# A change to a kernel

A Trainium2 kernel in raw Bass. Each change is traced through the code before it is run; then its result is given, and at the end why.

## The inputs

From the reference program:

~~~python
kernel_name = 'mk_sandwich_d1_jaxref_r8_91a45b'
~~~

The reference program's inputs, by name, type and shape:

~~~text
L0_attn_hidden_states: float32 [4, 512, 512]
L0_attn_q_codes: int32 [512, 4096]
L0_attn_q_scales: float32 [4, 4096]
L0_attn_k_codes: int32 [512, 1024]
L0_attn_k_scales: float32 [4, 1024]
L0_attn_v_codes: int32 [512, 1024]
L0_attn_v_scales: float32 [4, 1024]
L0_attn_o_codes: int32 [4096, 512]
L0_attn_o_scales: float32 [32, 512]
L0_ffn_gate_w: int32 [1376, 512]
L0_ffn_gate_s: float32 [1376]
L0_ffn_up_w: int32 [1376, 512]
L0_ffn_up_s: float32 [1376]
L0_ffn_down_w: int32 [512, 1376]
L0_ffn_down_s: float32 [512]
~~~

## The kernel

This version passes the check below. Parts that the changes do not touch are left out, as marked.

~~~python
from contextlib import ExitStack
import concourse.bass as bass
from concourse import mybir
F32 = mybir.dt.float32
F16 = mybir.dt.float16
I32 = mybir.dt.int32
ALU = mybir.AluOpType
ACT = mybir.ActivationFunctionType
AX = mybir.AxisListType.X
P = 128
NB, S, D = 4, 512, 512
NH, NKV, HD = 32, 8, 128
GS = 128
HG = NH // NKV
KT = D // P
TT = S // P
NT = NB * TT
UNITS = NKV * NB
QW, KW = HG * HD, HD
# ... lines 20 to 28 left out
H_DOWN = 1.0 / 16.0
QK_UP = 16.0
SCORE_SCALE = float(HD) ** -0.5 / (QK_UP * QK_UP)
MASKED = 32768.0
# ... lines 33 to 42 stand in the diff
def sequence(slots):
    return tuple(x for pieces in slots for x in ("O0", "O1", "O2") + pieces + ("O3",))
def made(U, r, h, slots, back=0):
    if h < back:
        U, r, h, slots = U - 1, 1 - r, h + HG, FULL
    names, result = sequence(slots), []
    for piece in slots[h - back]:
        if piece[0] in "KVQ":
            at = names.index(piece)
            upto = [name for name in names[:at + 1] if name[0] in "KVQ"]
            result.append((U + 1, 1 - r, piece, at % 2, pieces_before(U) + len(upto),
                           act_before(U) + sum(map(act_takes, upto))))
    return result
# ... lines 56 to 62 stand in the diff
    return sum(map(act_takes, START)) * (U + 1)
def rope_index(V, piece):
    return (HG + 1) * V + (0 if piece == "K" else 1 + int(piece[1]))
def after(eng, sem, value):
    if isinstance(value, int) and value <= 0:
        return
    eng.wait_ge(sem, value)
def flat(ap):
    return ap.rearrange("p a w -> p (a w)")
def layer(nc, x, w_codes, w_scales, o_codes, o_scales,
          gate_t, gate_s, up_t, up_s, down_t, down_s, cos_t, sin_t, ident_in, mask_in, out):
    ctx = ExitStack()
    with ctx:
        def sem(name):
            return ctx.enter_context(nc.semaphore(name))
        def psum(name, shape):
            return ctx.enter_context(nc.psum_tensor(name, shape, F32))
        def sb(name, shape, dt, where=ctx):
            return where.enter_context(nc.sbuf_tensor(name, shape, dt))
        ps_s = psum("ps_s", [P, 3, 512])
        ps_o = psum("ps_o", [P, 512])
        ps_t = psum("ps_t", [P, 2, 512])
        ps_p = psum("ps_p", [P, 2, 512])
        gu_bank = [ps_s[:, 0, :], ps_s[:, 1, :], ps_s[:, 2, :], ps_o[:, :]]
        row_bank = [ps_t[:, 0, :], ps_t[:, 1, :], ps_o[:, :]]
        y = sb("y", [P, NB, KT, S], F32)
        x_hi = sb("x_hi", [P, KT, NB * S], F16)
        x_lo = sb("x_lo", [P, KT, NB * S], F16)
        ffn_w = sb("ffn_w", [P, 2 * KT * DFF + FT * D], F16)
        gate_w = ffn_w[:, 0:KT * DFF].rearrange("p (k f) -> p k f", k=KT)
        up_w = ffn_w[:, KT * DFF:2 * KT * DFF].rearrange("p (k f) -> p k f", k=KT)
        down_w = ffn_w[:, 2 * KT * DFF:].rearrange("p (k d) -> p k d", k=FT)
# ... lines 95 to 101 stand in the diff
        ve = sb("ve", [P, 4], F32)
        rstd = sb("rstd", [P, 4], F32)
        minus_half = sb("minus_half", [P, 4], F32)
        swap = sb("swap", [P, 2, S], F32)
        rot = sb("rot", [P, 2, S], F32)
        xres, xn = swap, rot
        att = ctx.enter_context(ExitStack())
# ... lines 109 to 119 stand in the diff
        v_lo = sb("v_lo", [P, 2, S], F16, att)
# ... lines 121 to 128 stand in the diff
        sin = sb("sin", [P, S], F32, att)
        mask_f = sb("mask_f", [P, P], F32, att)
        big_id = sb("big_id", [P, P], F16, att)
        mask = sb("mask", [P, P], F16, att)
        neg_max = sb("neg_max", [P, 2, TT], F32, att)
        exp_bias = sb("exp_bias", [P, 2, TT], F32, att)
        exp_sum = sb("exp_sum", [P, 2, TT], F32, att)
        inv_sum = sb("inv_sum", [P, 2, TT], F32, att)
        att.close()
        silu = sb("silu", [P, 2, S], F32)
        hid = sb("hid", [P, 2, S], F32)
# ... lines 140 to 145 stand in the diff
        table_in = sem("table_in")
        w_in = [sem("w_in0"), sem("w_in1")]
        o_in = [sem("o_in0"), sem("o_in1")]
        ffn_in = sem("ffn_in")
        sc_in = sem("sc_in")
# ... lines 151 to 153 left out
        sp_passed = sem("sp_passed")
        half_set = sem("half_set")
        y_zero = sem("y_zero")
        sc_cv = sem("sc_cv")
# ... lines 158 to 166 left out
        w_prod = sem("w_prod")
# ... lines 168 to 172 left out
        piece_dve = sem("piece_dve")
        sin_done = sem("sin_done")
        rot_sum = sem("rot_sum")
        rot_hi = sem("rot_hi")
        rot_lo = sem("rot_lo")
        s_ps = sem("s_ps")
        max_done = sem("max_done")
        bias_done = sem("bias_done")
# ... lines 181 to 189 stand in the diff
        o_ps = sem("o_ps")
        o_add = sem("o_add")
        y_ps = sem("y_ps")
        m_step = sem("m_step")
# ... lines 194 to 212 left out
        def w_product(n):
            return prob[:, n % 2, 0:GW] if isinstance(n, int) and n < KT else w_val[:, :]
        block = ctx.enter_context(nc.Block())
        @block.sync
        def _(sp):
            def load_x(b):
                sp.dma_start(xs[:, b * TT:(b + 1) * TT, :],
                             x[b].rearrange("(t p) d -> p t d", p=P)).then_inc(x_in[b], 16)
            def load_w(n, buf):
                after(sp, w_prod, n - 1)
                sp.sem_inc(sp_passed)
                G, k = (n >> 2) & (NKV - 1), n & (KT - 1)
                sp.dma_start(w_code[:, buf, :],
                             w_codes[bass.ds(G, 1), bass.ds(k * P, P), :].rearrange("a p w -> p (a w)")
                             ).then_inc(w_in[buf], 16)
                sp.dma_start(w_scale[:, buf, :],
                             w_scales[bass.ds(G, 1), bass.ds(k, 1), :].rearrange("a k w -> (a k) w").to_broadcast([P, GW])
                             ).then_inc(w_in[buf], 16)
            def load_o(m, buf):
                after(sp, o_cent, m - 1)
                sp.sem_inc(sp_passed)
                H = m & (NH - 1)
                sp.dma_start(o_code[:, buf, :], o_codes[bass.ds(H * P, P), :]).then_inc(o_in[buf], 16)
            for i in range(TT):
                sp.dma_start(xs[:, i, :], x[0, i * P:(i + 1) * P, :]).then_inc(x0_in[i], 16)
            load_w(0, 0)
            sp.dma_start(ident[:, :], ident_in).then_inc(const_in, 16)
            load_w(1, 1)
            load_w(2, 0)
            load_w(3, 1)
            load_x(1)
            for t, src in ((cos, cos_t), (sin, sin_t), (mask_f, mask_in)):
                sp.dma_start(t[:, :], src).then_inc(table_in, 16)
            load_x(2)
            load_x(3)
            sp.dma_start(wo_scale[:, :, :], o_scales).then_inc(table_in, 16)
            for m in range(2):
                load_o(m, m)
            load_w(4, 0)
            load_w(5, 1)
            for m in range(2, 5):
# ... lines 254 to 272 stand in the diff
                        load_res((c + 1) * TT + i)
                for i in range(TT):
                    t = c * TT + i
                    sp.wait_ge(out_rdy, t + 1)
                    sp.dma_start(out[t // TT, (t % TT) * P:(t % TT + 1) * P, :], z[:, i, :]).then_inc(out_dma[i], 16)
            for i in range(TT):
                sp.wait_ge(out_dma[i], 16 * NB)
        @block.gpsimd
        def _(pool):
# ... lines 282 to 286 left out
            def dequant_w(n, buf):
                pool.wait_ge(w_in[buf], 32 * ((n >> 1) + 1))
                after(pool, w_lod, n)
                pool.sem_inc(pool_passed)
                pool.tensor_scalar(w_val[:, :], w_code[:, buf, :], -8.0, 1.0, ALU.add, ALU.mult).then_inc(w_cent, 1)
                pool.wait_ge(w_cent, n - KT + 1)
                pool.tensor_tensor(w_val[:, :], w_val[:, :], w_scale[:, buf, :], ALU.mult).then_inc(w_prod, 1)
            def rotate(V, vpar, piece, acted, taken):
# ... lines 295 to 297 left out
                pool.wait_ge(piece_dve, taken)
                pool.wait_ge(sin_done, rope_index(V, piece) + 1)
                pool.tensor_tensor(rot[:, buf, :], rot[:, buf, :], swap[:, buf, :], ALU.add).then_inc(rot_sum, 1)
            def normalise(n, hp):
                pool.wait_ge(inv_done, n + 1)
                pool.sem_inc(pool_passed)
                for group in GROUPS:
                    for i in group:
                        a = P_AT[i]
                        t = prob[:, hp, a:a + (i + 1) * P]
                        pool.tensor_scalar(t, t, inv_sum[:, hp, i:i + 1], P_UP, ALU.mult, ALU.mult).then_inc(norm_done, 1)
# ... lines 309 to 330 left out
            def unit(U, r, slots, last=False, first=False):
                for h in range(HG):
                    if not (first and h == 0):
                        for V, vpar, piece, bank, taken, acted in made(U, r, h, slots, 1):
                            if piece != "V":
                                rotate(V, vpar, piece, acted, taken)
                    if not (last and h == HG - 1):
                        normalise(U * HG + h + 1, (h + 1) % 2)
                    if last and h:
                        power(2 * h - 1)
                    if last:
                        power(2 * h)
                    if h == 1 and not last:
                        dequant_w(U + 5, (r + 1) % 2)
# ... lines 345 to 360 left out
        def _(act):
            def w_high(n):
                act.wait_ge(w_prod, n + 1)
                act.activation(flat(w_hi[:, bass.ds(n & (2 * KT - 1), 1), :]), w_product(n), ACT.Copy,
                               scale=W_UP).then_inc(w_hid, 1)
            def o_centre(m, buf):
                act.wait_ge(o_in[buf], 16 * ((m >> 1) + 1))
                act.activation(flat(wo[:, bass.ds(m & (2 * HG - 1), 1), :]), o_code[:, buf, :], ACT.Copy,
                               bias=-8.0).then_inc(o_cent, 1)
            def xt_high(b):
                for t in range(b * TT, (b + 1) * TT):
                    act.wait_ge(xt_ps, t + 1)
                    act.activation(x_hi[:, :, t * P:(t + 1) * P],
                                   row_bank[t % 3].rearrange("p (k c) -> p k c", k=KT),
                                   ACT.Copy, scale=X_UP).then_inc(xt_hi, 1)
            def rope_high(V, vpar, piece):
                buf = rope_index(vpar, piece) % 2
                if piece == "K":
                    dst = k_hi[:, vpar, :]
                    after(act, s_ps, (V - 1) * HG * NG)
                else:
                    dst = q_hi[:, int(piece[1]), :]
                    after(act, s_ps, ((V - 1) * HG + int(piece[1]) + 1) * NG)
                act.wait_ge(rot_sum, rope_index(V, piece) + 1)
                act.activation(dst, rot[:, buf, :], ACT.Copy).then_inc(rot_hi, 1)
            def take(V, vpar, piece, bank, n):
                act.wait_ge(piece_ps, n + 1)
                if piece == "V":
                    after(act, ot_ps, (V - 1) * HG)
                    act.activation(v_hi[:, vpar, :], ps_p[:, bank, :], ACT.Copy,
                                   scale=1.0 / (X_UP * W_UP)).then_inc(piece_act, 1)
                else:
                    buf = rope_index(vpar, piece) % 2
                    after(act, rot_sum, rope_index(V, piece) - 1)
                    act.activation(swap[0:64, buf, :], ps_p[64:128, bank, :], ACT.Copy).then_inc(piece_act, 1)
                    act.activation(swap[64:128, buf, :], ps_p[0:64, bank, :], ACT.Copy).then_inc(piece_act, 1)
            def start_piece(j):
                take(0, 0, START[j], j % 2, j)
            def start_rope(j):
# ... lines 400 to 406 stand in the diff
                        w = (i + 1) * P
# ... lines 408 to 421 stand in the diff
                act.activation(ot_hi[:, hp, :], ps_o[:, :], ACT.Copy, scale=O_UP / P_UP).then_inc(ot_hid, 1)
            def rows_out(t, bank):
                act.wait_ge(y_ps, t + 1)
                act.activation(rows_of(t), bank.rearrange("p (k c) -> p k c", k=KT), ACT.Copy).then_inc(y_read, 1)
            def xn_high(t, bank):
                act.wait_ge(m_xt, t + 1)
                act.activation(x_hi[:, :, t * P:(t + 1) * P], bank.rearrange("p (k c) -> p k c", k=KT),
                               ACT.Copy, scale=X_UP).then_inc(m_xhi, 1)
            act.wait_ge(const_in, 16)
            act.activation(big_id[:, :], ident[:, :], ACT.Copy, scale=MASKED).then_inc(mask_set, 1)
            w_high(0)
            xt_high(0)
            for n in range(1, KT):
# ... lines 435 to 444 left out
            act.activation(mask[:, :], mask_f[:, :], ACT.Copy, scale=-MASKED).then_inc(mask_set, 1)
            act.mul(wo_scale[:, :, :], wo_scale[:, :, :], 1.0 / O_UP).then_inc(sc_cv, 1)
# ... lines 447 to 451 left out
            xt_high(3)
            exps(0, 0)
            start_piece(5)
            start_rope(4)
# ... lines 456 to 477 stand in the diff
                                rope_high(V, vpar, piece)
                    else:
                        start_rope(5)
                    if not (last and h == HG - 1):
                        exps(n + 1, (h + 1) % 2)
                    for V, vpar, piece, bank, taken, acted in made(U, r, h, slots):
                        take(V, vpar, piece, bank, taken - 1)
                    for piece in slots[h]:
# ... lines 486 to 492 stand in the diff
                for r in range(2):
                    unit(2 * p + r, r, FULL)
# ... lines 495 to 502 stand in the diff
                rows = P if f < FT - 1 else FLAST
                act.wait_ge(hid_done, j + 1)
                after(act, d_ps, c * TT)
                act.activation(h_hi[0:rows, f, :], hid[0:rows, j % 2, :], ACT.Copy).then_inc(h_hid, 1)
            for c in range(NB):
                for f in range(FT):
                    j = c * FT + f
                    rows = P if f < FT - 1 else FLAST
                    if c + 1 < NB and f in (0, 2, 4, 6):
                        rows_out((c + 1) * TT + f // 2, ps_t[:, 0, :])
                    if c + 1 < NB and f in (4, 6, 8, 10):
                        xn_high((c + 1) * TT + (f - 4) // 2, ps_t[:, 1, :])
                    act.wait_ge(g_ps, j + 1)
                    after(act, hid_done, j - 1)
# ... lines 517 to 522 left out
        def _(pe):
            pe.wait_ge(const_in, 16)
            def xt(b):
                for t in range(b * TT, (b + 1) * TT):
                    pe.wait_ge(ln_done, t + 1)
                    after(pe, xt_lo, t - 2)
                    for k in range(KT):
                        mm = pe.transpose(row_bank[t % 3][:, k * P:(k + 1) * P], xs[:, t, k * P:(k + 1) * P], ident[:, :])
                    mm.then_inc(xt_ps, 1)
            def by_half(weights):
                return weights.rearrange("p (g k) w -> p g k w", g=2)
            def project(V, batch, piece, bank):
# ... lines 535 to 537 left out
                for k in range(KT):
# ... lines 539 to 544 left out
                    mm = pe.matmul(ps_p[:, bank, :], wl, xh, start=False, stop=(k == KT - 1))
                mm.then_inc(piece_ps, 1)
            def project_v(V, batch, bank):
                half = (V >> 2) & 1
                x0 = batch * S
                a = QW + KW
                for k in range(KT):
                    wh, wl = (flat(by_half(part)[:, bass.ds(half, 1), k, a:a + HD]) for part in (w_hi, w_lo))
                    for i in range(TT):
                        o = ps_p[:, bank, i * HD:(i + 1) * HD]
                        xh, xl = (part[:, k, x0 + i * P:x0 + (i + 1) * P] for part in (x_hi, x_lo))
                        pe.matmul(o, xh, wh, start=(k == 0 and i == 0), stop=False)
                        pe.matmul(o, xh, wl, start=False, stop=False)
                        mm = pe.matmul(o, xl, wh, start=False, stop=(k == KT - 1 and i == TT - 1))
                mm.then_inc(piece_ps, 1)
            def output(U, h, hp, nt, bank):
                w = flat(by_half(wo)[:, bass.ds((U >> 2) & 1, 1), h, nt * P:(nt + 1) * P])
                pe.matmul(ps_p[:, bank, :], w, ot_hi[:, hp, :], start=True, stop=False)
                pe.matmul(ps_p[:, bank, :], w, ot_lo[:, hp, :], start=False, stop=True).then_inc(o_ps, 1)
            def scores(n, U, upar, h, g):
                if g == 0:
                    pe.wait_ge(rot_lo, rope_index(U, f"Q{h}") + 1)
                    after(pe, exp_done, n * TT)
                for i in GROUPS[g]:
                    bank, col = S_AT[i]
                    w = (i + 1) * P
                    o = ps_s[:, bank, col:col + w]
                    qh, ql = q_hi[:, h, i * P:(i + 1) * P], q_lo[:, h, i * P:(i + 1) * P]
                    pe.matmul(o, qh, k_hi[:, upar, 0:w], start=True, stop=False)
                    pe.matmul(o, qh, k_lo[:, upar, 0:w], start=False, stop=False)
                    pe.matmul(o, ql, k_hi[:, upar, 0:w], start=False, stop=False)
# ... lines 576 to 601 stand in the diff
                    mm = pe.transpose(bank[:, k * P:(k + 1) * P],
                                      y[:, t // TT, k, (t % TT) * P:(t % TT + 1) * P], ident[:, :])
                mm.then_inc(y_ps, 1)
            def turn_xn(t, bank):
                pe.wait_ge(m_xn, t + 1)
                for k in range(KT):
                    mm = pe.transpose(bank[:, k * P:(k + 1) * P], xn[:, t % 2, k * P:(k + 1) * P], ident[:, :])
                mm.then_inc(m_xt, 1)
            def start_piece(j):
                after(pe, piece_dve, j - 1)
                if j == 0:
                    pe.wait_ge(xt_lo, TT)
                (project_v(0, 0, j % 2) if START[j] == "V" else project(0, 0, START[j], j % 2))
# ... lines 615 to 623 left out
            for g in range(NG):
                scores(0, 0, 0, 0, g)
            xt(3)
            start_piece(5)
            def unit(U, b, slots, last=False, first=False):
                r = b % 2
# ... lines 630 to 637 stand in the diff
                        outs, pieces = outs_before(U), pieces_before(U)
                    else:
                        outs = outs_before(U) + sum(q[0] == "O" for q in names[:idx - 1])
                        pieces = pieces_before(U) + sum(q[0] in "KVQ" for q in names[:idx - 1])
                    if ahead[0] == "O":
                        after(pe, o_add, outs)
                    elif ahead[0] == "Y":
                        pe.wait_ge(y_read, int(ahead[1]) + 1)
                    elif ahead[0] == "X":
                        pe.wait_ge(m_xlo, int(ahead[1]) + 1)
                    else:
# ... lines 649 to 664 stand in the diff
                    more = not (last and h == HG - 1)
                    nxt = (n + 1, U, r, h + 1) if h < HG - 1 else (n + 1, U + 1, (r + 1) % 2, 0)
                    if more:
# ... lines 668 to 682 stand in the diff
                        bank = ps_p[:, idx % 2, :]
                        if piece[0] == "Y":
                            turn_y(int(piece[1]), bank)
                        elif piece[0] == "X":
                            turn_xn(int(piece[1]), bank)
                        else:
                            if b == NB - 1 and piece == START[0]:
                                pe.wait_ge(w_lod, U + 5)
                            if piece == "V":
                                project_v(U + 1, (b + 1) % NB, idx % 2)
                            else:
# ... lines 694 to 700 stand in the diff
                for i in range(NB):
# ... lines 702 to 720 stand in the diff
                    j = c * FT + f
                    rows = P if f < FT - 1 else FLAST
                    if f == 0:
                        pe.wait_ge(m_xlo, (c + 1) * TT)
                    if c + 1 < NB and f in (0, 2, 4, 6):
                        t = (c + 1) * TT + f // 2
                        pe.wait_ge(y_read, t)
                        if t == (NB - 1) * TT:
                            pe.wait_ge(o_add, outs)
                        turn_y(t, ps_t[:, 0, :])
                    if c + 1 < NB and f in (4, 6, 8, 10):
                        t = (c + 1) * TT + (f - 4) // 2
                        pe.wait_ge(m_xlo, t)
                        turn_xn(t, ps_t[:, 1, :])
                    after(pe, silu_done, j - 1)
                    after(pe, hid_done, j - 1)
                    for w, bank, done in ((gate_w, 2 * (j % 2), g_ps), (up_w, 2 * (j % 2) + 1, u_ps)):
                        o = gu_bank[bank][0:rows, :]
                        for k in range(KT):
                            wk = w[:, k, f * P:f * P + rows]
                            pe.matmul(o, wk, x_hi[:, k, c * S:(c + 1) * S], start=(k == 0), stop=False)
                            mm = pe.matmul(o, wk, x_lo[:, k, c * S:(c + 1) * S], start=False, stop=(k == KT - 1))
                        mm.then_inc(done, 1)
                for i in range(TT):
                    t = c * TT + i
                    after(pe, z_done, t - 1)
                    if t < 2:
                        pe.wait_ge(o_add, outs)
                    for f in range(FT):
# ... lines 750 to 754 left out
                        mm = pe.matmul(ps_p[:, t % 2, :], h_lo[0:rows, f, i * P:(i + 1) * P], w,
                                       start=False, stop=(f == FT - 1))
                    mm.then_inc(d_ps, 1)
        @block.vector
        def _(dve):
            def w_low(n):
                dve.wait_ge(w_hid, n + 1)
                at = bass.ds(n & (2 * KT - 1), 1)
                dve.scalar_tensor_tensor(flat(w_lo[:, at, :]), w_product(n), W_UP, flat(w_hi[:, at, :]),
                                         ALU.mult, ALU.subtract).then_inc(w_lod, 1)
            def dequant(n):
                dve.wait_ge(w_in[n % 2], 32 * (n // 2 + 1))
                after(dve, w_lod, n - 1)
                dve.scalar_tensor_tensor(w_product(n), w_code[:, n % 2, :], -8.0, w_scale[:, n % 2, :],
                                         ALU.add, ALU.mult).then_inc(w_prod, 1)
# ... lines 770 to 778 left out
            def norm_rows(b):
                dve.wait_ge(ln_rstd, b + 1)
                for i in range(TT):
                    t = b * TT + i
                    dve.tensor_scalar(xs[:, t, :], xs[:, t, :], mv[:, i, 0:1], rstd[:, i:i + 1],
                                      ALU.subtract, ALU.mult).then_inc(ln_done, 1)
            def xt_low(b):
                for t in range(b * TT, (b + 1) * TT):
                    dve.wait_ge(xt_hi, t + 1)
                    dve.scalar_tensor_tensor(x_lo[:, :, t * P:(t + 1) * P],
                                             row_bank[t % 3].rearrange("p (k c) -> p k c", k=KT), X_UP,
                                             x_hi[:, :, t * P:(t + 1) * P], ALU.mult, ALU.subtract).then_inc(xt_lo, 1)
            def take(V, vpar, piece, bank, acted):
                dve.wait_ge(piece_act, acted)
                if piece == "V":
                    dve.scalar_tensor_tensor(v_lo[:, vpar, :], ps_p[:, bank, :], 1.0 / (X_UP * W_UP),
                                             v_hi[:, vpar, :], ALU.mult, ALU.subtract).then_inc(piece_dve, 1)
                else:
                    buf = rope_index(vpar, piece) % 2
                    after(dve, rot_lo, rope_index(V, piece) - 1)
                    dve.tensor_tensor(rot[:, buf, :], ps_p[:, bank, :], cos[:, :], ALU.mult).then_inc(piece_dve, 1)
            def rope_low(V, vpar, piece):
# ... lines 801 to 804 left out
                dve.tensor_tensor(lo, rot[:, buf, :], hi, ALU.subtract).then_inc(rot_lo, 1)
            def start_piece(j):
                if j == 0:
                    dve.wait_ge(table_in, 64)
                take(0, 0, START[j], j % 2, sum(map(act_takes, START[:j + 1])))
            def start_rope(j):
                rope_low(0, 0, START[j])
            def add_output(U, b, h, nt, bank, n):
                dve.wait_ge(o_ps, n + 1)
                tile = y[:, b, nt, :]
                scale = wo_scale[:, bass.ds(((U >> 2) & (NKV - 1)) * HG + h, 1), nt]
                dve.scalar_tensor_tensor(tile, ps_p[:, bank, :], scale, tile, ALU.mult, ALU.add).then_inc(o_add, 1)
            def maxima(n, hp, g):
                dve.wait_ge(s_ps, n * NG + g + 1)
                for i in GROUPS[g]:
                    bank, col = S_AT[i]
                    dve.tensor_reduce(neg_max[:, hp, i:i + 1], ps_s[:, bank, col:col + (i + 1) * P], AX, ALU.max,
                                      negate=True).then_inc(max_done, 1)
            def bias(n, hp):
                dve.wait_ge(max_done, (n + 1) * TT)
                after(dve, exp_done, (n - 1) * TT)
                dve.tensor_scalar(exp_bias[:, hp, :], neg_max[:, hp, :], SCORE_SCALE, None, ALU.mult).then_inc(bias_done, 1)
# ... lines 827 to 839 stand in the diff
                                         ALU.mult, ALU.subtract).then_inc(ot_lod, 1)
            norm_stats(0)
            dequant(0)
# ... lines 843 to 867 left out
            for g in range(NG):
# ... lines 869 to 875 left out
            dve.wait_ge(y_zero, NB)
            dve.wait_ge(sc_cv, 1)
            step, asked = [0], [0]
            def link(ins):
                step[0] += 1
                ins.then_inc(m_step, 1)
                dve.wait_ge(m_step, step[0])
# ... lines 883 to 891 left out
            def rows_first(t):
                dve.wait_ge(y_read, t + 1)
                statistics(rows_of(t))
            def rows_add(t):
                q = newest()
                link(dve.tensor_scalar(rows_of(t), rows_of(t), mv[:, q, 0:1], rstd[:, q:q + 1],
                                       ALU.subtract, ALU.mult))
                dve.wait_ge(res_in[t % 2], 16 * (t // 2 + 1))
                dve.tensor_tensor(rows_of(t), rows_of(t), xres[:, t % 2, :].rearrange("p (k c) -> p k c", k=KT),
# ... lines 901 to 903 left out
            def to_xn(t):
                q = newest()
                after(dve, m_xt, t - 1)
                dve.tensor_scalar(xn[:, t % 2, :].rearrange("p (k c) -> p k c", k=KT), rows_of(t), mv[:, q, 0:1],
                                  rstd[:, q:q + 1], ALU.subtract, ALU.mult).then_inc(m_xn, 1)
            def xn_low(t, bank):
# ... lines 910 to 927 stand in the diff
                    more = not (last and h == HG - 1)
                    taken_now = made(U, r, h, slots)
# ... lines 930 to 936 stand in the diff
                        maxima(n + 1, hp, 1)
# ... lines 938 to 945 stand in the diff
                                rope_low(V, vpar, piece)
                    else:
                        start_rope(5)
                    if more:
                        invert(n + 1, hp)
                    if last and h:
                        rows_add(h - 1)
                    if h == 3 and not last:
# ... lines 954 to 958 left out
                            xn_low(int(piece[1]), ps_p[:, names.index(piece) % 2, :])
                    out_tile(h, 3)
                    for V, vpar, piece, bank, taken, acted in taken_now[len(early):]:
# ... lines 962 to 977 stand in the diff
            with dve.Fori(0, UNITS // NB - 1) as p:
                for i in range(NB):
                    unit(NB * p + 2 + i, (2 + i) % NB, FULL)
            unit(UNITS - 2, NB - 2, FULL)
            unit(UNITS - 1, NB - 1, LAST, last=True)
            def hidden_low(c, f):
                j = c * FT + f
                rows = P if f < FT - 1 else FLAST
                dve.wait_ge(h_hid, j + 1)
# ... lines 987 to 995 stand in the diff
                q = newest()
                link(dve.tensor_scalar(z[:, i, :], z[:, i, :], mv[:, q, 0:1], rstd[:, q:q + 1],
                                       ALU.subtract, ALU.mult))
                zi = z[:, i, :].rearrange("p (k c) -> p k c", k=KT)
                dve.tensor_tensor(zi, zi, rows_of(t), ALU.add).then_inc(out_rdy, 1)
            for c in range(NB):
                for f in range(FT):
                    j = c * FT + f
                    rows = P if f < FT - 1 else FLAST
                    if c + 1 < NB and f in (4, 6, 8, 10):
                        xn_low((c + 1) * TT + (f - 4) // 2, ps_t[:, 1, :])
                    dve.wait_ge(silu_done, j + 1)
                    dve.wait_ge(u_ps, j + 1)
                    after(dve, h_lod, j - 1)
# ... lines 1010 to 1014 left out
                    if c + 1 < NB:
# ... lines 1016 to 1018 left out
                        if f in (0, 2, 4, 6):
                            rows_first(t)
# ... lines 1021 to 1023 left out
                for i in range(TT):
                    t = c * TT + i
                    dve.wait_ge(d_ps, t + 1)
                    after(dve, out_dma[i], 16 * c)
                    dve.tensor_tensor(z[:, i, :], ps_p[:, t % 2, :], down_f[:, :], ALU.mult).then_inc(z_done, 1)
# ... lines 1029 to 1073 left out
~~~

## The check

Each version is built for the chip and then run in the instruction-level simulator with its race detector on. The run must end, and the outputs must be finite and agree with the reference within bounds. A version can fail by a data race, a semaphore race, a deadlock, NaN or inf, wrong values, a read of memory that it has not written, or a refusal by the build. The simulator fills memory that was never written with NaN and refuses most reads of bytes that still belong to an earlier tile.

## Change 1, to the kernel above

~~~diff
--- before.py
+++ after.py
@@ -33,10 +33,10 @@
 GROUPS = ((3,), (2,), (1, 0))
 NG = len(GROUPS)
 S_AT = {3: (0, 0), 2: (1, 0), 1: (2, 0), 0: (2, 256)}
-T_AT = {3: (0, 0), 2: (1, 0), 1: (0, 0), 0: (0, 256)}
-P_AT = {3: 0, 2: 512, 1: 896, 0: 1152}
+P_AT = {2: 0, 3: 384, 0: 896, 1: 1024}
 PW = 1280
-DONE = (1, 2, 4)
+BLOCKS = PW // P
+RUNS = ((0, ((2, 2), (0, 2))), (1, ((2, 2), (1, 1))), (2, ((2, 2),)), (3, ((3, 1),)))
 FULL = (("K",), ("V", "Q0"), ("Q1",), ("Q2", "Q3"))
 LAST = (("Y0",), ("Y1",), ("Y2", "X0"), ("Y3", "X1"))
 START = ("K", "V", "Q0", "Q1", "Q2", "Q3")
@@ -56,7 +56,7 @@
 def pieces_before(U):
     return len(START) * (U + 1)
 def outs_before(U):
-    return HG * KT * U - KT
+    return HG * KT * U - 2 * KT
 def act_takes(piece):
     return 1 if piece == "V" else 2
 def act_before(U):
@@ -95,7 +95,6 @@
         xs = ffn_w[:, 0:2 * NT * D].bitcast(F32).rearrange("p (t d) -> p t d", d=D)
         gate_f = sb("gate_f", [P, FT], F32)
         up_f = sb("up_f", [P, FT], F32)
-        down_f = sb("down_f", [P, D], F32)
         ident = sb("ident", [P, P], F32)
         stats = sb("stats", [P, 4, 6], F32)
         mv = sb("mv", [P, 4, 2], F32)
@@ -109,11 +108,11 @@
         w_hi = sb("w_hi", [P, 2 * KT, GW], F16, att)
         w_lo = sb("w_lo", [P, 2 * KT, GW], F16, att)
         wo = sb("wo", [P, 2 * HG, D], F16, att)
-        wo_scale = sb("wo_scale", [P, NH, KT], F32, att)
         w_code = sb("w_code", [P, 2, GW], I32, att)
         w_scale = sb("w_scale", [P, 2, GW], F32, att)
         o_code = sb("o_code", [P, 2, D], I32, att)
         w_val = sb("w_val", [P, GW], F32, att)
+        wo_scale = sb("wo_scale", [P, NH, KT], F32, att)
         k_hi = sb("k_hi", [P, 2, S], F16, att)
         k_lo = sb("k_lo", [P, 2, S], F16, att)
         v_hi = sb("v_hi", [P, 2, S], F16, att)
@@ -121,8 +120,10 @@
         q_hi = sb("q_hi", [P, HG, S], F16, att)
         q_lo = sb("q_lo", [P, HG, S], F16, att)
         prob = sb("prob", [P, 2, PW], F32, att)
-        pt_hi = sb("pt_hi", [P, TT, S], F16, att)
-        pt_lo = sb("pt_lo", [P, TT, S], F16, att)
+        p_hi = sb("p_hi", [P, PW], F16, att)
+        p_lo = sb("p_lo", [P, PW], F16, att)
+        pt_hi = sb("pt_hi", [P, 2, BLOCKS, P], F16, att)
+        pt_lo = sb("pt_lo", [P, 2, BLOCKS, P], F16, att)
         ot_hi = sb("ot_hi", [P, 2, S], F16, att)
         ot_lo = sb("ot_lo", [P, 2, S], F16, att)
         cos = sb("cos", [P, S], F32, att)
@@ -140,6 +141,7 @@
         h_hi = sb("h_hi", [P, FT, S], F16)
         h_lo = sb("h_lo", [P, FT, S], F16)
         z = sb("z", [P, TT, D], F32)
+        down_f = sb("down_f", [P, D], F32)
         x_in = [sem(f"x_in{b}") for b in range(NB)]
         x0_in = [sem(f"x0_in{i}") for i in range(TT)]
         const_in = sem("const_in")
@@ -181,9 +183,10 @@
         exp_done = sem("exp_done")
         inv_done = sem("inv_done")
         norm_done = sem("norm_done")
-        t_ps = sem("t_ps")
-        pt_hid = sem("pt_hid")
-        pt_lod = sem("pt_lod")
+        p_hid = sem("p_hid")
+        p_lod = sem("p_lod")
+        pt_hi_in = sem("pt_hi_in")
+        pt_lo_in = sem("pt_lo_in")
         ot_ps = sem("ot_ps")
         ot_hid = sem("ot_hid")
         ot_lod = sem("ot_lod")
@@ -254,19 +257,37 @@
                 load_o(m, m % 2)
             for t, src in ((gate_f, gate_s), (up_f, up_s)):
                 sp.dma_start(t[:, :], src).then_inc(sc_in, 16)
-            sp.dma_start(down_f[:, :], down_s.rearrange("(a d) -> a d", a=1).to_broadcast([P, D])).then_inc(sc_in, 16)
-            def unit(U, r):
-                load_w(U + 6, r % 2)
-                load_o(U + 5, (r + 1) % 2)
-            with sp.Fori(0, UNITS // 2 - 1) as p:
-                for r in range(2):
-                    unit(2 * p + r, r)
+            def turn(n, hp):
+                after(sp, ot_ps, n - 1)
+                sp.sem_inc(sp_passed)
+                sp.wait_ge(p_hid, n + 1)
+                sp.sem_inc(sp_passed)
+                sp.dma_start_transpose(pt_hi[:, hp, :, :], p_hi[:, :]).then_inc(pt_hi_in, 16)
+                sp.wait_ge(p_lod, n + 1)
+                sp.sem_inc(sp_passed)
+                sp.dma_start_transpose(pt_lo[:, hp, :, :], p_lo[:, :]).then_inc(pt_lo_in, 16)
             def load_res(t):
                 after(sp, m_res, t - 1)
                 sp.dma_start(xres[:, t % 2, :], x[t // TT, (t % TT) * P:(t % TT + 1) * P, :]).then_inc(res_in[t % 2], 16)
-            sp.wait_ge(rot_sum, 5 * UNITS)
-            for t in range(TT):
-                load_res(t)
+            def unit(U, r, more=True, last=False):
+                for h in range(HG):
+                    turn(U * HG + h, h % 2)
+                    if h == 0 and more:
+                        load_w(U + 6, r % 2)
+                        load_o(U + 5, (r + 1) % 2)
+                    if last:
+                        if h == 0:
+                            sp.wait_ge(rot_sum, 5 * UNITS)
+                        load_res(h)
+            unit(0, 0)
+            unit(1, 1)
+            with sp.Fori(1, UNITS // 2 - 1) as p:
+                for r in range(2):
+                    unit(2 * p + r, r)
+            unit(UNITS - 2, 0, more=False)
+            unit(UNITS - 1, 1, more=False, last=True)
+            sp.wait_ge(w_prod, UNITS + 4)
+            sp.dma_start(down_f[:, :], down_s.rearrange("(a d) -> a d", a=1).to_broadcast([P, D])).then_inc(sc_in, 16)
             for c in range(NB):
                 if c + 1 < NB:
                     for i in range(TT):
@@ -400,7 +421,7 @@
                 rope_high(0, 0, START[j])
             def exps(n, hp):
                 act.wait_ge(bias_done, n + 1)
-                after(act, t_ps, (n - 1) * NG)
+                after(act, p_lod, n - 1)
                 for group in GROUPS:
                     for i in group:
                         bank, col = S_AT[i]
@@ -408,14 +429,10 @@
                         act.activation(prob[:, hp, P_AT[i]:P_AT[i] + w], ps_s[:, bank, col:col + w], ACT.Exp,
                                        bias=exp_bias[:, hp, i:i + 1], scale=SCORE_SCALE,
                                        accum_out=exp_sum[:, hp, i:i + 1]).then_inc(exp_done, 1)
-            def pt_high(n, g):
-                act.wait_ge(t_ps, n * NG + g + 1)
-                after(act, ot_ps, n)
-                for i in GROUPS[g]:
-                    bank, col = T_AT[i]
-                    act.activation(pt_hi[:, 0:i + 1, i * P:(i + 1) * P],
-                                   ps_t[:, bank, col:col + (i + 1) * P].rearrange("p (j c) -> p j c", j=i + 1),
-                                   ACT.Copy).then_inc(pt_hid, 1)
+            def p_high(n, hp):
+                act.wait_ge(norm_done, (n + 1) * TT)
+                after(act, pt_hi_in, 16 * n)
+                act.activation(p_hi[:, :], prob[:, hp, :], ACT.Copy).then_inc(p_hid, 1)
             def ot_high(n, hp):
                 act.wait_ge(ot_ps, n + 1)
                 after(act, o_ps, (n - 1) * KT)
@@ -456,22 +473,19 @@
             o_centre(2, 0)
             o_centre(3, 1)
             def ffn_scales():
-                act.wait_ge(sc_in, 48)
+                act.wait_ge(sc_in, 32)
                 act.mul(gate_f[:, :], gate_f[:, :], 1.0 / X_UP).then_inc(sc_cv, 1)
                 act.mul(up_f[:, :], up_f[:, :], H_DOWN / X_UP).then_inc(sc_cv, 1)
-                act.mul(down_f[:, :], down_f[:, :], 1.0 / H_DOWN).then_inc(sc_cv, 1)
             def unit(U, r, slots, last=False, first=False):
                 for h in range(HG):
                     n = U * HG + h
                     if h == 3 and not last:
                         after(act, o_ps, outs_before(U) + 4)
                         o_centre(U + 4, r % 2)
-                    pt_high(n, 0)
+                    p_high(n, h % 2)
                     if h == 2 and not last:
                         act.wait_ge(piece_ps, pieces_before(U))
                         w_high(U + 5)
-                    pt_high(n, 1)
-                    pt_high(n, 2)
                     if not (first and h == 0):
                         for V, vpar, piece, bank, taken, acted in made(U, r, h, slots, 1):
                             if piece != "V":
@@ -486,7 +500,8 @@
                         if piece[0] in "XY":
                             (xn_high if piece[0] == "X" else rows_out)(
                                 int(piece[1]), ps_p[:, sequence(slots).index(piece) % 2, :])
-                    ot_high(n, h % 2)
+                    if not (first and h == 0):
+                        ot_high(n - 1, (h - 1) % 2)
             unit(0, 0, FULL, first=True)
             unit(1, 1, FULL)
             with act.Fori(1, UNITS // 2 - 1) as p:
@@ -495,8 +510,11 @@
             ffn_scales()
             unit(UNITS - 2, 0, FULL)
             unit(UNITS - 1, 1, LAST, last=True)
+            ot_high(UNITS * HG - 1, 1)
             xn_high(TT - 2, ps_t[:, 0, :])
             xn_high(TT - 1, ps_t[:, 1, :])
+            act.wait_ge(sc_in, 48)
+            act.mul(down_f[:, :], down_f[:, :], 1.0 / H_DOWN).then_inc(sc_cv, 1)
             act.wait_ge(sc_cv, 4)
             def hidden_high(c, f):
                 j = c * FT + f
@@ -576,26 +594,21 @@
                     mm = pe.matmul(ps_s[:, bank, col + i * P:col + w], big_id[:, :], mask[:, :],
                                    start=False, stop=True)
                 mm.then_inc(s_ps, 1)
-            def transposes(n, hp, g):
-                pe.wait_ge(norm_done, n * TT + DONE[g])
-                if g == 2:
-                    pe.wait_ge(pt_lod, n * TT + DONE[0])
-                for i in GROUPS[g]:
-                    bank, col = T_AT[i]
-                    for j in range(i + 1):
-                        mm = pe.transpose(ps_t[:, bank, col + j * P:col + (j + 1) * P],
-                                          prob[:, hp, P_AT[i] + j * P:P_AT[i] + (j + 1) * P], ident[:, :])
-                mm.then_inc(t_ps, 1)
-            def attend(n, U, upar, h):
-                pe.wait_ge(pt_lod, (n + 1) * TT)
+            def attend(n, upar, h, hp, before):
+                pe.wait_ge(pt_hi_in, 16 * (n + 1))
+                pe.wait_ge(pt_lo_in, 16 * (n + 1))
                 if h == 0:
-                    pe.wait_ge(piece_dve, pieces_before(U - 1) + 2)
-                for j in range(TT):
-                    o = ps_o[:, j * P:S]
+                    pe.wait_ge(piece_dve, before + 2)
+                for j, runs in RUNS:
                     vh, vl = v_hi[:, upar, j * HD:(j + 1) * HD], v_lo[:, upar, j * HD:(j + 1) * HD]
-                    pe.matmul(o, vh, pt_hi[:, j, j * P:S], start=(j == 0), stop=False)
-                    pe.matmul(o, vh, pt_lo[:, j, j * P:S], start=False, stop=False)
-                    mm = pe.matmul(o, vl, pt_hi[:, j, j * P:S], start=False, stop=(j == TT - 1))
+                    for i, count in runs:
+                        o = ps_o[:, i * P:(i + count) * P]
+                        a = P_AT[i] // P + j
+                        step = (P_AT[i + 1] - P_AT[i]) // P if count == 2 else 1
+                        ph, pl = (part[:, hp, a:a + (count - 1) * step + 1:step, :] for part in (pt_hi, pt_lo))
+                        pe.matmul(o, vh, ph, start=(j == 0 and i == 2), stop=False)
+                        pe.matmul(o, vh, pl, start=False, stop=False)
+                        mm = pe.matmul(o, vl, ph, start=False, stop=(j == TT - 1))
                 mm.then_inc(ot_ps, 1)
             def turn_y(t, bank):
                 for k in range(KT):
@@ -630,8 +643,8 @@
                 names = sequence(slots)
                 idx = 0
                 def bank_free():
-                    if first and idx < 5:
-                        pe.wait_ge(piece_dve, len(START))
+                    if first and idx < 10:
+                        pe.wait_ge(piece_dve, len(START) + sum(q[0] in "KVQ" for q in names[:max(0, idx - 1)]))
                         return
                     ahead = (sequence(FULL)[-2:] + names)[idx]
                     if idx < 2:
@@ -649,16 +662,16 @@
                         pe.wait_ge(piece_dve, pieces)
                 def out_tile(n, h, nt):
                     nonlocal idx
-                    if not (first and h == 0):
+                    if not (first and h < 2):
                         bank_free()
                         if nt == 0:
-                            pe.wait_ge(ot_lod, n)
-                        if h == 0:
-                            output(U - 1, HG - 1, 1, nt, idx % 2)
+                            pe.wait_ge(ot_lod, n - 1)
+                        if h < 2:
+                            output(U - 1, HG - 2 + h, h, nt, idx % 2)
                         else:
-                            if b == 0 and h == 1 and nt == 0:
+                            if b == 0 and h == 2 and nt == 0:
                                 pe.wait_ge(o_cent, U + 4)
-                            output(U, h - 1, (h - 1) % 2, nt, idx % 2)
+                            output(U, h - 2, h - 2, nt, idx % 2)
                     idx += 1
                 for h in range(HG):
                     n = U * HG + h
@@ -668,15 +681,16 @@
                         scores(*nxt, 0)
                     if first and h == 0:
                         pe.wait_ge(xt_lo, NT)
-                    transposes(n, h % 2, 0)
-                    transposes(n, h % 2, 1)
                     if more:
                         scores(*nxt, 1)
                     out_tile(n, h, 0)
                     out_tile(n, h, 1)
                     if more:
                         scores(*nxt, 2)
-                    transposes(n, h % 2, 2)
+                    if h:
+                        attend(n - 1, r, h - 1, (h - 1) % 2, pieces_before(U - 1))
+                    elif not first:
+                        attend(n - 1, 1 - r, HG - 1, 1, 0)
                     out_tile(n, h, 2)
                     for piece in slots[h]:
                         bank_free()
@@ -694,7 +708,6 @@
                                 project(U + 1, (b + 1) % NB, piece, idx % 2)
                         idx += 1
                     out_tile(n, h, 3)
-                    attend(n, U, r, h)
             unit(0, 0, FULL, first=True)
             unit(1, 1, FULL)
             with pe.Fori(0, UNITS // NB - 1) as p:
@@ -702,19 +715,20 @@
                     unit(NB * p + 2 + i, (2 + i) % NB, FULL)
             unit(UNITS - 2, NB - 2, FULL)
             unit(UNITS - 1, NB - 1, LAST, last=True)
-            outs = outs_before(UNITS) + KT
-            def last_output(nt):
+            outs = outs_before(UNITS) + 2 * KT
+            def last_output(h, nt):
                 if nt == 0:
-                    pe.wait_ge(ot_lod, UNITS * HG)
+                    pe.wait_ge(ot_lod, (UNITS - 1) * HG + h + 1)
                     pe.wait_ge(m_xlo, 2)
-                pe.wait_ge(o_add, outs - 4 + max(0, nt - 1))
-                output(UNITS - 1, HG - 1, 1, nt, nt % 2)
+                pe.wait_ge(o_add, outs - (HG - h) * KT + max(0, nt - 1))
+                output(UNITS - 1, h, h % 2, nt, nt % 2)
+            for nt in range(KT):
+                last_output(HG - 2, nt)
             turn_xn(TT - 2, ps_t[:, 0, :])
-            last_output(0)
-            last_output(1)
+            attend(UNITS * HG - 1, (UNITS - 1) % 2, HG - 1, 1, 0)
             turn_xn(TT - 1, ps_t[:, 1, :])
-            last_output(2)
-            last_output(3)
+            for nt in range(KT):
+                last_output(HG - 1, nt)
             pe.wait_ge(ffn_in, 64)
             for c in range(NB):
                 for f in range(FT):
@@ -827,13 +841,10 @@
             def invert(n, hp):
                 dve.wait_ge(exp_done, (n + 1) * TT)
                 dve.reciprocal(inv_sum[:, hp, :], exp_sum[:, hp, :]).then_inc(inv_done, 1)
-            def pt_low(n, g):
-                dve.wait_ge(pt_hid, n * TT + DONE[g])
-                for i in GROUPS[g]:
-                    bank, col = T_AT[i]
-                    dve.tensor_tensor(pt_lo[:, 0:i + 1, i * P:(i + 1) * P],
-                                      ps_t[:, bank, col:col + (i + 1) * P].rearrange("p (j c) -> p j c", j=i + 1),
-                                      pt_hi[:, 0:i + 1, i * P:(i + 1) * P], ALU.subtract).then_inc(pt_lod, 1)
+            def p_low(n, hp):
+                dve.wait_ge(p_hid, n + 1)
+                after(dve, pt_lo_in, 16 * n)
+                dve.tensor_tensor(p_lo[:, :], prob[:, hp, :], p_hi[:, :], ALU.subtract).then_inc(p_lod, 1)
             def ot_low(n, hp):
                 dve.wait_ge(ot_hid, n + 1)
                 dve.scalar_tensor_tensor(ot_lo[:, hp, :], ps_o[:, :], O_UP / P_UP, ot_hi[:, hp, :],
@@ -910,18 +921,18 @@
                 dve.wait_ge(m_xhi, t + 1)
                 dve.scalar_tensor_tensor(x_lo[:, :, t * P:(t + 1) * P], bank.rearrange("p (k c) -> p k c", k=KT), X_UP,
                                          x_hi[:, :, t * P:(t + 1) * P], ALU.mult, ALU.subtract).then_inc(m_xlo, 1)
-            def add_last(nt):
-                add_output(UNITS - 1, NB - 1, HG - 1, nt, nt % 2, outs_before(UNITS) + nt)
+            def add_last(h, nt):
+                add_output(UNITS - 1, NB - 1, h, nt, nt % 2, outs_before(UNITS) + (h - HG + 2) * KT + nt)
             def unit(U, b, slots, last=False, first=False):
                 r = b % 2
                 names = sequence(slots)
                 def out_tile(h, nt):
                     at = [i for i, name in enumerate(names) if name == f"O{nt}"][h]
                     before = outs_before(U) + h * KT + nt
-                    if h:
-                        add_output(U, b, h - 1, nt, at % 2, before)
+                    if h > 1:
+                        add_output(U, b, h - 2, nt, at % 2, before)
                     elif not first:
-                        add_output(U - 1, (b - 1) % NB, HG - 1, nt, at % 2, before)
+                        add_output(U - 1, (b - 1) % NB, HG - 2 + h, nt, at % 2, before)
                 for h in range(HG):
                     n = U * HG + h
                     hp = (h + 1) % 2
@@ -930,7 +941,7 @@
                     early = taken_now[:-1] if len(slots[h]) == 2 and not last else []
                     if more:
                         maxima(n + 1, hp, 0)
-                    pt_low(n, 0)
+                    p_low(n, h % 2)
                     out_tile(h, 0)
                     out_tile(h, 1)
                     if more:
@@ -938,8 +949,6 @@
                         maxima(n + 1, hp, 2)
                         bias(n + 1, hp)
                     out_tile(h, 2)
-                    pt_low(n, 1)
-                    pt_low(n, 2)
                     if not (first and h == 0):
                         for V, vpar, piece, bank, taken, acted in made(U, r, h, slots, 1):
                             if piece != "V":
@@ -962,16 +971,17 @@
                         take(V, vpar, piece, bank, acted)
                     if last and h:
                         to_xn(h - 1)
+                    if last:
+                        rows_first(h)
+                    if not (first and h == 0):
+                        ot_low(n - 1, (h - 1) % 2)
                     if last and h == HG - 1:
-                        ot_low(n, h % 2)
-                        rows_first(h)
-                        add_last(0)
+                        add_last(HG - 2, 0)
                         rows_add(h)
-                        add_last(1)
+                        add_last(HG - 2, 1)
                         to_xn(h)
-                    else:
-                        if last:
-                            rows_first(h)
+                        add_last(HG - 2, 2)
+                        add_last(HG - 2, 3)
                         ot_low(n, h % 2)
             unit(0, 0, FULL, first=True)
             unit(1, 1, FULL)
@@ -987,9 +997,9 @@
                 dve.tensor_tensor(h_lo[0:rows, f, :], hid[0:rows, j % 2, :], h_hi[0:rows, f, :],
                                   ALU.subtract).then_inc(h_lod, 1)
             xn_low(TT - 2, ps_t[:, 0, :])
-            add_last(2)
             xn_low(TT - 1, ps_t[:, 1, :])
-            add_last(3)
+            for nt in range(KT):
+                add_last(HG - 1, nt)
             dve.wait_ge(sc_cv, 4)
             def finish(t):
                 i = t % TT
~~~

### Trace

1. The hunks, in order.
   - Constants: `P_AT` reordered, `T_AT` and `DONE` dropped, `BLOCKS` and `RUNS` added. `outs_before` loses a further `KT`.
   - SBUF: `down_f` moves behind `z`; `wo_scale` moves behind `w_val`; `p_hi`, `p_lo` and double-buffered `pt_hi`, `pt_lo` appear.
   - Semaphores: `p_hid`, `p_lod`, `pt_hi_in`, `pt_lo_in` replace `t_ps`, `pt_hid`, `pt_lod`.
   - SP: `turn` issues two DMA transposes per head; units are peeled; the `down_f` load comes after the units.
   - ACT: `p_high`; `ot_high` runs one head later; the `down_f` scaling comes later.
   - PE: transposes removed, `attend` one head late, outputs two heads late, new tail.
   - DVE: `p_low`, later `ot_low`, new `add_last` order.

2. Probability layout. Widths are 384, 512, 128, 256 at 0, 384, 896, 1024, which ends at 1280 with no gap or overlap, so `p_high` reads only written columns. `RUNS`, j=0: i=2 gives a=0, step 3, blocks 0 and 3; i=0 gives a=7, step 1, blocks 7 and 8. j=1: blocks 1, 4 and 9. j=2: blocks 2, 5. j=3: block 6. Every (i, j) lands on its own block. `start` is true only for the first matmul. The Trainium skill's PSUM page says it clears the whole bank's bits, so columns 0:256 are then overwritten by their first matmul and added to later. The strided operand is in-row, [P, 2, 128], for a 256-column output.

3. The transposes. F16, 128 partitions, SBUF destination, issued from SP: the skill's DMA page requires 2-byte data and HWDGE. It warns against two transposing streams; only SP's appears. [P, 1280] to [P, 10, 128] is ten 128-square blocks, key on the partition, as `vh` needs.

4. Do DMAs share a count in flight? `p_high(n)` waits `pt_hi_in` 16n before raising `p_hid` to n+1, and SP waits for that. For n=1, transpose 0 has reached 16 first. `p_low` does likewise with `pt_lo_in`. One DMA per semaphore is in flight; each count is full before the next.

5. Buffer reuse.
   - `pt[hp]`: `turn(n)` waits `ot_ps` n-1, so attends 0..n-2 are finished. Sound.
   - `prob[hp]`: `exps(n)` waits `p_lod` n-1, so `p_low(n-2)` has read it; `p_high(n-2)` precedes that.
   - `p_hi`: can `p_high(n+1)` overwrite it under `p_low(n)`? It waits `norm_done` (n+2)*4. Pool's `normalise(n+1)` waits `inv_done` n+2, from `invert(n+1)`, behind `p_low(n)` on DVE. The skill calls VectorE's queue strict FIFO, and a held or following instruction starts when the pipe is drained. The chain closes it.
   - `inv_sum` and `exp_sum`: `p_low(n-1)` waited on its normalised data before `invert(n+1)`.

6. `ps_o` has one bank. `attend(n-1)` at iteration n must follow `ot_low(n-2)`. `pt_lo_in` does not show this, since `p_low(n-1)` precedes `ot_low(n-2)` on DVE. The line before it does: `out_tile(n, h, 0)` has `pe.wait_ge(ot_lod, n - 1)`, skipped only at first h<2, when head 0 has no predecessor and `xt_lo` NT guards the row bank. At the tail, `last_output(2, 0)` waits `ot_lod` 127 before `attend(127)`.

7. V buffers. ACT waits `ot_ps` (V-1)*4 before writing V. In unit U that is 4U, reached by the attend at h=0, before PE's V projection at h=1. `attend` for head 0 waits `piece_dve` 6U+2, K and V of unit U. The h=0 call passes 1-r, the old unit's buffer.

8. Output numbering. At U=0, h=2 the base is -8+8=0. At U=1, h=0 it is 8: heads 0 and 1 are finished, and head 2 of unit 0 follows. At U=31, h=3 the base is 500, ending at 504. Tail: `outs` is 512; `last_output(2, …)` waits 504, 504, 505, 506 and `last_output(3, …)` waits 508, 508, 509, 510. `add_last` numbers are 504..511. Both sides match.

9. Bank reuse in the first unit. K at idx 3 waits 6, V at idx 8 waits 7, Q0 at idx 9 waits 7. Idx 11 waits 9 pieces, which covers V in bank 0 for idx 12, whose `o_add` value is 0. Idx 13 waits 1. No projection is overwritten early.

10. `wo` reuse: `o_centre(U+4)` waits 16U-4 outputs. At U=4 it replaces head 0's weights used through unit 3; 60 outputs cover unit 3's heads 0..2. U=5, 6 and 7 have more slack, and this repeats every four units. `ot_hi` reuse: `ot_high(n)` waits (n-1)*4 outputs, heads through n-2.

11. Aliased memory. With GW=768, the att area is `w_hi` and `w_lo` 0–24576, `wo` to 32768, `w_code` to 38912, `w_scale` to 45056. For FT=11 the later area is `silu`, `hid` to 8192, `h_hi`, `h_lo` to 30720, `z` to 38912, `down_f` to 40960. `down_f` lies on `w_scale` buffer 0. SP waits `w_prod` 36; loads and products run 0..35, so all readers are done. `wo_scale` at 52224 is not touched while `add_last` reads it.

12. Space. Base before att, with FT=11 and DFF at most 1408: `y`, `x_hi`, `x_lo` 65536; `ffn_w` at most 33792; `gate_f`, `up_f` 88; `ident` 512; small statistics 176; `swap`, `rot` 8192: 108296. Att: 52224 through `w_val`, `wo_scale` 512, k/v 8192, q 8192, `prob` 10240, p 5120, pt 10240, ot 4096, cos and sin 4096, masks 1024, small 128: 104064. The sum is 212360 against about 212,800. It fits narrowly; DFF's exact value is left out.

13. Scale loads. ACT waits `sc_in` 32; could the third load fill that? It follows `w_prod` 36, whose `dequant_w(35)` is behind a unit-30 normalise needing ACT's unit-30 exps, after the wait. `sc_cv` still totals 4.

14. Deadlock search. `turn(0)` needs `p_high(0)`, the first unit work of ACT. `load_o(U+5)` at h=0 waits `o_cent` U+4, met by `o_centre(U+3)` one unit earlier. In the last unit `load_res(0)` waits `rot_sum` 160, raised by rotations at h=0. `load_res(2)` needs `m_res` 1 from `rows_add(0)` at h=1; `load_res(3)` needs 2 from h=2. `turn(127)` needs `ot_ps` 126, from h=2. Tail: `ot_low(127)` needs `attend(127)`, which follows head 2's outputs; DVE adds those before it. ACT takes `ot_high(127)` before `xn_high`, matching DVE. No cycle appears.

15. Weighing. Data, counts and reuse all close. The riskiest new access is `p_high(n+1)` writing the single-buffered `p_hi`, closed by `inv_done` behind `p_low(n)`. Residual risk lies in the narrow SBUF sum and in builder handling of the strided operand. The forecast is that it will pass.

Verdict before the run: it passes the check (chance of passing: 77 in 100).

### Result

The version passed the check. It also gave the right result on a Trainium2 chip.

## Why change 1 passed

A near version deadlocked:

~~~text
DeadlockException: Deadlock detected!
simulate(): machine quiescent with 42 timeline(s) still parked — deadlock:
  core 0 I-1882: parked on SemWait { wait: SyncWait { sync_type: semaphore, id: 149, ant_name: Some("bias_done"), wait_mode: sem_ge_imm, wait_value: Some(128), wait_reg: None }, receive_overhead_ns: 4 }
  core 0 I-416: parked on SemWait { wait: SyncWait { sync_type: semaphore, id: 154, ant_name: Some("p_lod"), wait_mode: sem_ge_imm, wait_value: Some(127), wait_reg: None }, receive_overhead_ns: 0 }
[cut]
~~~

From that version to this one:

~~~diff
--- before.py
+++ after.py
@@ -267,10 +267,17 @@
                 sp.sem_inc(sp_passed)
                 sp.dma_start_transpose(pt_lo[:, hp, :, :], p_lo[:, :]).then_inc(pt_lo_in, 16)
-            def unit(U, r, last=False):
+            def load_res(t):
+                after(sp, m_res, t - 1)
+                sp.dma_start(xres[:, t % 2, :], x[t // TT, (t % TT) * P:(t % TT + 1) * P, :]).then_inc(res_in[t % 2], 16)
+            def unit(U, r, more=True, last=False):
                 for h in range(HG):
                     turn(U * HG + h, h % 2)
-                    if h == 0 and not last:
+                    if h == 0 and more:
                         load_w(U + 6, r % 2)
                         load_o(U + 5, (r + 1) % 2)
+                    if last:
+                        if h == 0:
+                            sp.wait_ge(rot_sum, 5 * UNITS)
+                        load_res(h)
             unit(0, 0)
             unit(1, 1)
@@ -278,14 +285,8 @@
                 for r in range(2):
                     unit(2 * p + r, r)
-            unit(UNITS - 2, 0, last=True)
-            unit(UNITS - 1, 1, last=True)
+            unit(UNITS - 2, 0, more=False)
+            unit(UNITS - 1, 1, more=False, last=True)
             sp.wait_ge(w_prod, UNITS + 4)
             sp.dma_start(down_f[:, :], down_s.rearrange("(a d) -> a d", a=1).to_broadcast([P, D])).then_inc(sc_in, 16)
-            def load_res(t):
-                after(sp, m_res, t - 1)
-                sp.dma_start(xres[:, t % 2, :], x[t // TT, (t % TT) * P:(t % TT + 1) * P, :]).then_inc(res_in[t % 2], 16)
-            sp.wait_ge(rot_sum, 5 * UNITS)
-            for t in range(TT):
-                load_res(t)
             for c in range(NB):
                 if c + 1 < NB:
~~~

The easiest place to break is SP's single instruction stream in the last unit. DVE's `rows_add(0)` at h=1 runs `dve.wait_ge(res_in[t % 2], 16 * (t // 2 + 1))`, so it needs `load_res(0)` before DVE can reach `p_low(126)` and `bias(127)` at h=2.

The passing version issues `load_res(h)` after each last-unit `turn`. `load_res(0)` follows `turn(124)`, which needs nothing from DVE later than `p_lod` 125 at h=0. The same step repeats: `load_res(1)` follows `turn(125)`, `load_res(2)` follows `turn(126)`, and each is issued before the `rows_add` that needs it. `load_res(2)` and `load_res(3)` wait `m_res` 1 and 2, which come from earlier rows.

The near version put all `load_res` calls behind `turn(127)`. The message shows waits on `p_lod` 127, which is SP's `turn(126)`, and on `bias_done` 128, which is ACT's `exps(127)`. By the code DVE is then parked in `rows_add(0)` on `res_in[0]`, since its load comes after `turn(127)`; the cut message does not print that wait. SP needs DVE's `p_low(126)`, and DVE needs SP's load.

The deciding rule is from the code: blocking waits on one engine's stream hold everything issued after them.

The trace in hindsight. The forecast was right. Step 14 decided it, with SP's `load_res` placement and correct `m_res` values, but it never named DVE's `res_in` wait, the edge that closes the near version's cycle.

Step 5 is false in "a held or following instruction starts when the pipe is drained": the Vector page says a next op that is not held starts earlier. The `p_hi` chain through `inv_done` was accepted by the run.

The recounted figures hold: 504 to 511, 16U-4, and 212360 against about 212,800. Steps 11 and 12 rest on left-out `FT`, `GW` and `DFF`. Step 3's block layout was a reading of an unprinted builder rule. The pass settles the doubts on space, the strided operand and that layout.

To carry over. When per-head DMA issues with waits are added to a queue that also carries another engine's loads, check for the last unit that each load is issued before any wait that can be met only after the engine that consumes the load has moved on.
